# A change to a kernel

A Trainium2 kernel in raw Bass. Each change is traced through the code before it is run; then its result is given, and at the end why.

## The inputs

From the reference program:

~~~python
kernel_name = 'mk_gnn_resnorm_d2_gnn_r8_a61ec8'
~~~

The reference program's inputs, by name, type and shape:

~~~text
x: float32 [384, 1024]
src: int32 [6528]
dst: int32 [6528]
edge_type_5: int32 [6528]
L0_gnn_edge_type_weights: float32 [4]
L0_gnn_wq: float32 [1024, 1024]
L0_gnn_bq: float32 [1024]
L0_gnn_wk: float32 [1024, 1024]
L0_gnn_bk: float32 [1024]
L0_gnn_wv: float32 [1024, 1024]
L0_gnn_bv: float32 [1024]
L0_gnn_wiq: float32 [1024, 1024]
L0_gnn_biq: float32 [1024]
L0_gnn_wik: float32 [1024, 1024]
L0_gnn_bik: float32 [1024]
L0_gnn_wiv: float32 [1024, 1024]
L0_gnn_biv: float32 [1024]
L0_gnn_wo: float32 [1024, 1024]
L0_gnn_bo: float32 [1024]
L1_gnn_rms_w: float32 [1024]
L1_gnn_W_down: float32 [1024, 256]
L1_gnn_Wl: float32 [256, 256]
L1_gnn_Wr: float32 [256, 256]
L1_gnn_att: float32 [4, 64]
L1_gnn_W_up: float32 [256, 1024]
~~~

## The kernel

This version passes the check below. Parts that the changes do not touch are left out, as marked.

~~~python
from contextlib import ExitStack
import numpy as np
import concourse.bass as bass
from concourse import mybir
F32 = mybir.dt.float32
F32R = mybir.dt.float32r
I32 = mybir.dt.int32
U32 = mybir.dt.uint32
BF16 = mybir.dt.bfloat16
ALU = mybir.AluOpType
ACT = mybir.ActivationFunctionType
AX = mybir.AxisListType
P = 128
N = 384
NT = N // P
F = 1024
FT = F // P
H0, D0 = 16, 64
SCALE0 = 1.0 / 8.0
H1, D1 = 4, 64
HID = H1 * D1
HG = HID + H1
E = 6528
# ... lines 24 to 29 stand in the diff
EPS_LN = 1e-5
# ... lines 31 to 36 stand in the diff
FT_ORDER = [6, 7, 0, 1, 2, 3, 4, 5]
BQ, BK, BV, BIQ, BIK, RMSW = range(6)
def evac_number(g):
    if g < V2_:
        return g
# ... lines 42 to 48 stand in the diff
            return ctx.enter_context(nc.sbuf_tensor(name, shape, dt))
        def sem(name):
# ... lines 51 to 57 stand in the diff
        w_hi = sb("w_hi", [P, RING, F], F32R)
        w_lo = sb("w_lo", [P, RING, F], F32R)
        xn = sb("xn", [P, NT, F], F32)
        colv = sb("colv", [P, 6, FT], F32)
        ident = sb("ident", [P, P], F32)
        ident_r = sb("ident_r", [P, P], F32R)
        later_mask = sb("later_mask", [P, P], BF16)
# ... lines 65 to 67 left out
        w4 = sb("w4", [P, 4], F32)
        sp = sb("sp", [P, 4, 4], F32)
        ints = sb("ints", [P, 3, ET], I32)
# ... lines 71 to 73 left out
        key0 = sb("key0", [P, ET], F32)
        key1 = sb("key1", [P, ET], F32)
        wedge = sb("wedge", [P, ET], F32)
        wtmp = sb("wtmp", [P, ET], F32)
        same = sb("same", [P, ET], F32)
        later = sb("later", [P, ET], F32)
        keep = sb("keep", [P, ET], F32)
# ... lines 81 to 88 stand in the diff
        stats = sb("stats", [P, NT, 2, 6], F32)
        mv = sb("mv", [P, NT, 2], F32)
        st1 = sb("st1", [P, NT, 8], F32)
        count = sb("count", [P, NT, N], F32)
        score_e = sb("score_e", [P, GT * (EG + 1), H1], F32)
        g_att = sb("g_att", [P, NT, 2 * H1], F32)
        m1 = sb("m1", [P, NT, 4, H1], F32)
        K = 1024
# ... lines 97 to 99 left out
        def at(name, offset, shape, dt):
            return nc.alloc_sbuf_tensor_at(name, shape, dt, offset=base + offset)
        xT_hi = at("xT_hi", 0, [P, FT, N], F32R)
        xT_lo = at("xT_lo", 12 * K, [P, FT, N], F32R)
# ... lines 104 to 109 left out
        v2_hi = at("v2_hi", 72 * K, [P, NT, F], F32R)
        v2_lo = at("v2_lo", 84 * K, [P, NT, F], F32R)
        q2_hi = at("q2_hi", 96 * K, [P, 2, N], F32R)
        q2_lo = at("q2_lo", 99 * K, [P, 2, N], F32R)
        s_buf = at("s_buf", 102 * K, [P, 2, NT, N], F32)
        pt_hi = at("pt_hi", 111 * K, [P, 2, NT, N], F32R)
# ... lines 116 to 125 stand in the diff
        o2_hi = at("o2_hi", 0, [P, 2, N], F32R)
        o2_lo = at("o2_lo", 3 * K, [P, 2, N], F32R)
        b_hi = at("b_hi", 24 * K, [P, FT, N], F32R)
        b_lo = at("b_lo", 36 * K, [P, FT, N], F32R)
        src_row = at("src_row", 48 * K, [P, E], I32)
# ... lines 131 to 134 left out
        z_buf = at("z_buf", 116 * K, [P, 2, GT, HID], F32)
        za_buf = at("za_buf", 122 * K, [P, 2, GT, HID], F32)
        att_row = at("att_row", 134 * K, [P, HID], F32)
        sc0 = at("sc0", 24 * K, [P, NT, N * H1], F32)
        sc1 = at("sc1", 42 * K, [P, NT, N * H1], F32)
# ... lines 140 to 146 stand in the diff
        bo_loaded = sem("bo_loaded")
        att_loaded = sem("att_loaded")
        w_loaded = [sem(f"w_loaded{i}") for i in range(RAW)]
        w_hi_ready = sem("w_hi_ready")
        w_lo_ready = sem("w_lo_ready")
        xhi_ready = sem("xhi_ready")
        xlo_ready = sem("xlo_ready")
        evac_hi = sem("evac_hi")
        evac_lo = sem("evac_lo")
        proj_done = sem("proj_done")
        v2_done = sem("v2_done")
        v2_sum = sem("v2_sum")
        v2_hi_ready = sem("v2_hi_ready")
        v2_lo_ready = sem("v2_lo_ready")
        consts = sem("consts")
        ident_ready = sem("ident_ready")
        pool_step = sem("pool_step")
        keys_ready = sem("keys_ready")
        softplus_in = sem("softplus_in")
        act_step = sem("act_step")
# ... lines 167 to 176 stand in the diff
        xb_ready = sem("xb_ready")
        dve_step = sem("dve_step")
        qk_done = sem("qk_done")
        s_ready = sem("s_ready")
        exp_done = sem("exp_done")
# ... lines 182 to 222 left out
        def tile_ahead(h):
            return 1 if h == 0 else h // 2 + 1 if h % 2 == 1 and 1 < h < H0 - 1 else None
        def rows(h):
            return slice(64 * (h % 2), 64 * (h % 2) + 64)
        def xT_raw_sum(i):
# ... lines 228 to 234 stand in the diff
                eng.wait_ge(out0_done, 2 * NT)
            elif g == LR:
                eng.wait_ge(lr_done, NT)
            else:
                eng.wait_ge(proj_done, evac_number(g) + 1)
        @block.sync
        def _(eng):
            def load_chunk(g):
                if g >= RAW:
# ... lines 244 to 258 stand in the diff
                if g == DOWN + 1:
                    eng.wait_ge(av_done, H0)
                    eng.dma_start(src_row[:], srcL.partition_broadcast(P)).then_inc(rows_loaded, 16)
                    eng.dma_start(dst_row[:], dstL.partition_broadcast(P)).then_inc(rows_loaded, 16)
                    eng.wait_ge(xb_ready, 1)
                    eng.dma_start(att_row[:], att.partition_broadcast(P)).then_inc(att_loaded, 16)
            for i in range(2):
                eng.wait_ge(score_put[i], 16 * ((ET + NT + 1 - i) // 2))
            eng.wait_ge(msg_done, GT * (EG + 1))
# ... lines 268 to 270 left out
                       .then_inc(scores_loaded[r], 16)
            for r in range(NT):
                eng.wait_ge(x2_ready, r + 1)
                eng.dma_start(out[r * P:(r + 1) * P, :], xn[:, r, :]).then_inc(stored, 16)
# ... lines 275 to 286 stand in the diff
            eng.iota(node_id[:], pattern=[[P, NT]], base=0, channel_multiplier=1,
                     allow_small_or_imprecise_dtypes=True)
            eng.iota(dump_row[:], pattern=[[0, 1]], base=NN, channel_multiplier=1,
                     allow_small_or_imprecise_dtypes=True)
            for r in range(NT):
                eng.iota(self_idx[:, r:r + 1], pattern=[[0, 1]], base=r * P * (N + 1), channel_multiplier=N + 1)
            eng.wait_ge(pool_step, 3)
            eng.affine_select(out=ident[:], in_=ident[:], compare_op=ALU.not_equal, fill=1.0,
                              base=0, pattern=[[-1, P]], channel_multiplier=1).then_inc(consts, 1)
            eng.affine_select(out=later_mask[:], in_=later_mask[:], compare_op=ALU.is_ge, fill=1.0,
# ... lines 297 to 332 stand in the diff
                ins = eng.tensor_tensor(xn[:, r, :], xn[:, r, :], bias_row[:], ALU.add)
            ins.then_inc(xb_ready, 1)
            for t in range(NT + ET):
                if t % GT == 0:
                    eng.wait_ge(score_ready, t // GT + 1)
# ... lines 338 to 343 left out
        def _(eng):
            def split(g):
                if g >= CHUNKS:
                    return
                eng.wait_ge(w_loaded[g % RAW], 16 * (g // RAW + 1))
                if g >= RING:
                    wait_used(eng, g - RING)
                eng.activation(w_hi[:, g % RING, :], w_raw[:, g % RAW, :], ACT.Copy).then_inc(w_hi_ready, 1)
            def evac(g, dst, bias):
# ... lines 353 to 382 stand in the diff
            for g in range(Q0, Q2_):
                split(g + AHEAD)
                evac(g, a_hi[:, g - Q0, :], colv[:, BQ, g - Q0:g - Q0 + 1])
            split(Q2_ + AHEAD)
            evac(Q2_, q2_hi[:, 0, :], colv[:, BIQ, 0:1])
            def out_hi(k):
                eng.wait_ge(av_done, k + 1)
                eng.activation(oT_hi[rows(k), k // 2, :], bank[7][rows(k), 0:N], ACT.Copy).then_inc(oT_hi_ready, 1)
            def prob_hi(k, i):
                c = NT * k + i
                eng.wait_ge(t_done, c + 1)
                eng.activation(pt_hi[:, k % 2, i, :], bank[5 + c % 2][:, 0:N], ACT.Copy).then_inc(pt_hi_ready, 1)
            def exponential(h, r):
                eng.wait_ge(s_ready, NT * h + r + 1)
                eng.activation(s_buf[:, h % 2, r, :], s_buf[:, h % 2, r, :], ACT.Exp, scale=-1.0,
                               bias=neg_max[:, h, r:r + 1], accum_out=row_sum[:, h, r:r + 1]).then_inc(exp_done, 1)
            for h in range(H0 + 1):
# ... lines 400 to 406 left out
                if h >= 1:
                    prob_hi(h - 1, 2)
                if h < H0:
                    exponential(h, 1)
# ... lines 411 to 419 stand in the diff
            for r in range(NT):
                eng.wait_ge(var_ready, r + 1)
                eng.activation(st1[:, r, 2:4], st1[:, r, 0:2], ACT.Sqrt).then_inc(std_ready, 1)
            split(DOWN)
            split(DOWN + 1)
            for n, ft in enumerate(FT_ORDER):
                eng.wait_ge(bt_done, n + 1)
                eng.activation(b_hi[:, ft, :], bank[ft][:, 0:N], ACT.Copy, scale=colv[:, RMSW, ft:ft + 1]).then_inc(b_hi_ready, 1)
            split(LR)
            split(UP)
            for f in range(2):
                eng.wait_ge(proj_done, evac_number(DOWN + f) + 1)
                eng.activation(h_hi[:, f, :], bank[6 + f][:, 0:N], ACT.Copy).then_inc(evac_hi, 1)
# ... lines 433 to 440 left out
            for g in range(EG + 1):
                for i in range(GT):
                    eng.wait_ge(msg_done, GT * g + i + 1)
# ... lines 444 to 452 left out
            def normalise1(r):
                eng.wait_ge(sum1_ready, r + 1)
                for h in range(H1):
                    eng.activation(p1[:, r, h, :], p1[:, r, h, :], ACT.Copy, scale=m1[:, r, 3, h:h + 1]).then_inc(p1_ready, 1)
# ... lines 457 to 462 left out
            for h in range(H1 + 1):
                if h < H1:
                    for i in range(NT):
# ... lines 466 to 469 left out
                        eng.activation(at_hi[:, h % 2, i, :], bank[c % 4][:, 0:N], ACT.Copy).then_inc(at_hi_ready, 1)
                if h >= 1:
                    k = h - 1
                    eng.wait_ge(av1_done, k + 1)
                    eng.activation(o2_hi[rows(k), k // 2, :], bank[6 + k % 2][rows(k), 0:N], ACT.Copy).then_inc(o2_hi_ready, 1)
# ... lines 475 to 478 left out
        def _(eng):
            steps = [0]
            def link(ins):
                steps[0] += 1
                ins.then_inc(dve_step, 1)
                eng.wait_ge(dve_step, steps[0])
            def split(g):
                if g >= CHUNKS:
                    return
                eng.wait_ge(w_hi_ready, g + 1)
                eng.tensor_tensor(w_lo[:, g % RING, :], w_raw[:, g % RAW, :], w_hi[:, g % RING, :].bitcast(F32),
                                  ALU.subtract).then_inc(w_lo_ready, 1)
            def evac(g, dst, hi, bias):
                n = evac_number(g)
                eng.wait_ge(evac_hi, n + 1)
                eng.scalar_tensor_tensor(out=dst, in0=bank[n % 2][:, 0:N], scalar=bias, in1=hi.bitcast(F32),
                                         op0=ALU.add, op1=ALU.subtract).then_inc(evac_lo, 1)
            def dedupe(j):
                if j >= EG:
                    return
# ... lines 499 to 520 stand in the diff
            eng.scalar_tensor_tensor(out=key0[:], in0=srcf[:], scalar=float(N), in1=dstf[:], op0=ALU.mult,
                                     op1=ALU.add).then_inc(keys_ready, 1)
            link(eng.scalar_tensor_tensor(out=key1[:], in0=dstf[:], scalar=float(N), in1=srcf[:], op0=ALU.mult,
                                          op1=ALU.add))
            eng.scalar_tensor_tensor(out=sp[:, 0, :], in0=w4[:], scalar=-1.0, in1=w4[:], op0=ALU.mult,
                                     op1=ALU.max).then_inc(softplus_in, 1)
# ... lines 527 to 532 stand in the diff
            link(eng.tensor_scalar(sp[:, 2, :], sp[:, 3, :], 1.0 / SCALE0, None, ALU.mult))
            link(eng.tensor_scalar(init_mask[:], diag[:], -FAR, FAR, ALU.mult, ALU.add))
            eng.scalar_tensor_tensor(out=init_mask[:], in0=diag[:], scalar=sp[:, 2, 3:4], in1=init_mask[:],
                                     op0=ALU.mult, op1=ALU.add).then_inc(init_ready, 1)
# ... lines 537 to 542 left out
            for g in range(V0, V2_):
                split(g + AHEAD)
                if g > V0:
                    dedupe(g - V0 - 1)
                evac(g, a_lo[:, g - V0, :], a_hi[:, g - V0, :], colv[:, BV, g - V0:g - V0 + 1])
# ... lines 548 to 579 stand in the diff
                                  oT_hi[rows(k), k // 2, :].bitcast(F32), ALU.subtract).then_inc(oT_lo_ready, 1)
            def prob_lo(k, i):
                c = NT * k + i
                eng.wait_ge(pt_hi_ready, c + 1)
                eng.tensor_tensor(pt_lo[:, k % 2, i, :], bank[5 + c % 2][:, 0:N], pt_hi[:, k % 2, i, :].bitcast(F32),
                                  ALU.subtract).then_inc(pt_lo_ready, 1)
            def score(h, r):
                eng.wait_ge(qk_done, NT * h + r + 1)
                eng.tensor_tensor_reduce(s_buf[:, h % 2, r, :], bank[2 + r][:, 0:N], mask[:, r, :], -SCALE0,
                                         -FAR, ALU.add, ALU.min, neg_max[:, h, r:r + 1]).then_inc(s_ready, 1)
            for h in range(H0 + 1):
# ... lines 591 to 596 left out
                if h >= 1:
                    prob_lo(h - 1, 1)
                if h < H0:
                    score(h, 1)
# ... lines 601 to 610 stand in the diff
                    for r in range(NT):
# ... lines 612 to 621 stand in the diff
            def residual(r, done):
                for c in range(2):
                    eng.wait_ge(done, 2 * r + c + 1)
                    s = slice(512 * c, 512 * c + 512)
                    link(eng.tensor_tensor(xn[:, r, s], bank[2 * r + c], xn[:, r, s], ALU.add))
                    ins = eng.bn_stats(stats[:, r, c, :], xn[:, r, s])
# ... lines 628 to 630 left out
            for r in range(NT):
                residual(r, out0_done)
                link(eng.tensor_scalar(st1[:, r, 0:1], mv[:, r, 1:2], EPS_LN, None, ALU.add))
                eng.scalar_tensor_tensor(out=st1[:, r, 1:2], in0=st1[:, r, 0:1], scalar=EPS_RMS, in1=mv[:, r, 1:2],
                                         op0=ALU.mult, op1=ALU.add).then_inc(var_ready, 1)
# ... lines 636 to 641 left out
            def onehots(g):
                if g >= EG:
                    return
                if g >= 2:
                    eng.wait_ge(msg_done, GT * g)
                for s, row in enumerate((src_row, dst_row)):
                    for r in range(NT):
                        ins = eng.tensor_scalar(onehot[:, g % 2, NT * s + r, :], row[:, GT * P * g:GT * P * (g + 1)],
                                                node_id[:, r:r + 1], None, ALU.is_equal)
                ins.then_inc(onehot_ready, 1)
            for n, ft in enumerate(FT_ORDER):
                eng.wait_ge(b_hi_ready, n + 1)
                eng.scalar_tensor_tensor(out=b_lo[:, ft, :], in0=bank[ft][:, 0:N], scalar=colv[:, RMSW, ft:ft + 1],
                                         in1=b_hi[:, ft, :].bitcast(F32), op0=ALU.mult, op1=ALU.subtract) \
                   .then_inc(b_lo_ready, 1)
            split(LR)
            for f in range(2):
# ... lines 659 to 665 stand in the diff
                link(eng.tensor_tensor(za_buf[:, 0, 0:2, :], bank[2 + r].rearrange("p (s f) -> p s f", s=2),
                                       att_row[:].unsqueeze(1).to_broadcast([P, 2, HID]), ALU.mult))
                eng.tensor_reduce(g_att[:, r, :], za_buf[:, 0, 0:2, :].rearrange("p s (h d) -> p (s h) d", h=H1),
                                  AX.X, ALU.add).then_inc(g_ready, 1)
# ... lines 670 to 672 left out
                eng.tensor_tensor(lr_lo[:, r, :, HID:HG], g_att[:, r, :].rearrange("p (s h) -> p s h", s=2),
                                  lr_hi[:, r, :, HID:HG].bitcast(F32), ALU.subtract).then_inc(lr_lo_ready, 1)
# ... lines 675 to 681 left out
            for g in range(EG + 1):
                if g >= 1:
                    onehots(g + 1)
                eng.wait_ge(z_ready, GT * (g + 1))
                ins = eng.tensor_tensor(za_buf[:, g % 2, :, :], z_buf[:, g % 2, :, :],
                                        att_row[:].unsqueeze(1).to_broadcast([P, GT, HID]), ALU.mult)
                ins.then_inc(z_used, 1)
# ... lines 689 to 695 left out
            def maxima1(r):
# ... lines 697 to 699 left out
                eng.tensor_scalar(m1[:, r, 1, :], m1[:, r, 0, :], -1.0, None, ALU.mult).then_inc(max1_ready, 1)
            def sums1(r):
                for h in range(H1):
                    eng.wait_ge(exp1_done, H1 * r + h + 1)
                    ins = eng.tensor_tensor_reduce(p1[:, r, h, :], p1[:, r, h, :], count[:, r, :], 1.0, 0.0,
# ... lines 705 to 715 left out
            for h in range(H1 + 1):
                if h < H1:
                    for i in range(NT):
                        c = NT * h + i
                        eng.wait_ge(at_hi_ready, c + 1)
                        eng.tensor_tensor(at_lo[:, h % 2, i, :], bank[c % 4][:, 0:N], at_hi[:, h % 2, i, :].bitcast(F32),
                                          ALU.subtract).then_inc(at_lo_ready, 1)
                if h >= 1:
                    k = h - 1
                    eng.wait_ge(o2_hi_ready, k + 1)
                    eng.tensor_tensor(o2_lo[rows(k), k // 2, :], bank[6 + k % 2][rows(k), 0:N],
                                      o2_hi[rows(k), k // 2, :].bitcast(F32), ALU.subtract).then_inc(o2_lo_ready, 1)
            for r in range(NT):
                residual(r, up_done)
                eng.tensor_scalar(st1[:, r, 0:1], mv[:, r, 1:2], EPS_LN, None, ALU.add).then_inc(var_ready, 1)
                eng.wait_ge(std_ready, NT + r + 1)
                link(eng.reciprocal(st1[:, r, 4:5], st1[:, r, 2:3]))
                eng.tensor_scalar(xn[:, r, :], xn[:, r, :], mv[:, r, 0:1], st1[:, r, 4:5], ALU.subtract,
                                  ALU.mult).then_inc(x2_ready, 1)
        @block.tensor
        def _(eng):
# ... lines 737 to 749 left out
            def project(g, src, kts, inputs_evac=None):
                b = bank[evac_number(g) % 2][:, 0:N]
                for kt in kts:
                    if inputs_evac is not None:
                        eng.wait_ge(evac_lo, inputs_evac + kt + 1)
                    mm = product(b, chunk(g, slice(kt * P, kt * P + P)), (src[0][:, kt, :], src[1][:, kt, :]),
                                 kt == 0, kt == FT - 1)
                if kts[-1] == FT - 1:
                    mm.then_inc(proj_done, 1)
            def keyrows(j):
                if j >= EG:
                    return
                if j >= 2:
                    eng.wait_ge(idx_ready, j - 1)
                for i in range(GT):
                    t = GT * j + i
                    mm = eng.matmul(bank[6 + j % 2][:, P * i:P * i + P], key0[:, t:t + 1].to_broadcast([P, P]), ident[:],
                                    start=True, stop=True)
                mm.then_inc(keyrow_ready, 1)
            every = list(range(FT))
            for g in range(V0, V2_):
# ... lines 771 to 785 stand in the diff
                wait_chunk(g)
                for r in range(NT):
# ... lines 788 to 795 stand in the diff
                    eng.wait_ge(v2_sum, g - K0 + 1)
# ... lines 797 to 802 stand in the diff
                project(g, (a_hi, a_lo), every, evac_number(K0) if g == K2_ else None)
            for g in range(Q0, Q2_):
                wait_chunk(g)
                free_bank(g)
                project(g, (xT_hi, xT_lo), every)
            wait_chunk(Q2_)
            free_bank(Q2_)
            project(Q2_, (a_hi, a_lo), every, evac_number(Q0))
            eng.wait_ge(v2_lo_ready, 6)
            eng.wait_ge(idx_ready, EG)
            def scores(h):
                t = h // 2
                eng.wait_ge(evac_lo, evac_number(Q2_) + t + 1)
# ... lines 816 to 821 left out
            def turn(k, i):
# ... lines 823 to 827 left out
                for r in range(NT):
                    mm = eng.transpose(bank[5 + c % 2][:, r * P:r * P + P], s_buf[:, k % 2, r, i * P:i * P + P], ident[:])
                mm.then_inc(t_done, 1)
            def weigh(k):
# ... lines 832 to 834 left out
                for i in range(NT):
                    eng.wait_ge(pt_lo_ready, NT * k + i + 1)
                    mm = product(bank[7][:, 0:N], (v2_hi[:, i, c], v2_lo[:, i, c]),
                                 (pt_hi[:, k % 2, i, :], pt_lo[:, k % 2, i, :]), i == 0, i == NT - 1)
                mm.then_inc(av_done, 1)
            def output_part(kt, r, halves=range(2)):
                a = (oT_hi[:, kt, r * P:r * P + P], oT_lo[:, kt, r * P:r * P + P])
                for c in halves:
                    mm = product(bank[2 * r + c], a, chunk(O0 + kt, slice(512 * c, 512 * c + 512)), kt == 0, kt == FT - 1)
                return mm
            for h in range(H0 + 1):
# ... lines 846 to 852 left out
                if h == 0:
                    wait_chunk(Q2_ + 1)
                    free_bank(Q2_ + 1)
                    project(Q2_ + 1, (a_hi, a_lo), every)
                elif 2 <= h < H0 - 2:
                    t = h // 2 + 1
                    if h % 2 == 0:
                        wait_chunk(Q2_ + t)
# ... lines 861 to 864 left out
                if h == H0 - 1:
                    for kt in range(RING):
                        wait_chunk(O0 + kt)
                        output_part(kt, 0)
            for kt in range(RING):
                for r in range(1, NT):
                    mm = output_part(kt, r)
                mm.then_inc(out0_part, 1)
            for r in range(NT):
                for c in range(2):
                    for kt in range(RING, FT):
                        if r == 0 and c == 0:
                            wait_chunk(O0 + kt)
                            eng.wait_ge(oT_lo_ready, 2 * kt + 2)
                        mm = output_part(kt, r, [c])
                    mm.then_inc(out0_done, 1)
            for ready, tiles in ((1, [(0, 6), (0, 7), (0, 0), (0, 1)]),
# ... lines 882 to 884 left out
                for r, ft in tiles:
                    mm = eng.transpose(bank[ft][:, r * P:r * P + P], xs[:, r, ft * P:ft * P + P], ident[:])
# ... lines 887 to 890 left out
            for n, kt in enumerate(FT_ORDER):
                for f in range(2):
                    eng.wait_ge(b_lo_ready, min(n + 1 + f, FT))
                    mm = product(bank[6 + f][:, 0:N], chunk(DOWN + f, slice(kt * P, kt * P + P)),
                                 (b_hi[:, kt, :], b_lo[:, kt, :]), n == 0, n == FT - 1)
                    if n == FT - 1:
                        mm.then_inc(proj_done, 1)
            wait_chunk(LR)
            eng.wait_ge(b_lo_ready, FT)
            for r in range(NT):
                for f in range(2):
                    eng.wait_ge(evac_lo, evac_number(DOWN) + f + 1)
                    mm = product(bank[2 + r], (h_hi[:, f, r * P:r * P + P], h_lo[:, f, r * P:r * P + P]),
                                 chunk(LR, slice(512 * f, 512 * f + 512)), f == 0, f == 1)
                mm.then_inc(lr_done, 1)
            eng.wait_ge(ident_ready, 1)
            for g in range(EG + 1):
                if g >= 1:
                    eng.wait_ge(onehot_ready, g)
                for i in range(GT):
# ... lines 911 to 921 left out
                    for n, (hot, s, r) in enumerate(parts):
                        eng.matmul(b, hot, lr_hi[:, r, s, :], start=(n == 0), stop=False)
                        mm = eng.matmul(b, hot, lr_lo[:, r, s, :], start=False, stop=(n == len(parts) - 1))
                    mm.then_inc(msg_done, 1)
            for h in range(H1 + 1):
                if h < H1:
                    eng.wait_ge(p1_ready, H1 * (NT - 1) + h + 1)
                    for i in range(NT):
# ... lines 930 to 932 left out
                        for r in range(NT):
                            mm = eng.transpose(bank[c % 4][:, r * P:r * P + P], p1[:, r, h, i * P:i * P + P], ident[:])
                        mm.then_inc(t1_done, 1)
                if h >= 1:
# ... lines 937 to 940 left out
                    for i in range(NT):
                        eng.wait_ge(at_lo_ready, NT * k + i + 1)
                        mm = product(bank[6 + k % 2][:, 0:N], (lr_hi[:, i, 0, c], lr_lo[:, i, 0, c]),
                                     (at_hi[:, k % 2, i, :], at_lo[:, k % 2, i, :]), i == 0, i == NT - 1)
                    mm.then_inc(av1_done, 1)
            wait_chunk(UP + 1)
            eng.wait_ge(o2_lo_ready, H1)
            for r in range(NT):
                for c in range(2):
                    for f in range(2):
                        mm = product(bank[2 * r + c], (o2_hi[:, f, r * P:r * P + P], o2_lo[:, f, r * P:r * P + P]),
                                     chunk(UP + f, slice(512 * c, 512 * c + 512)), f == 0, f == 1)
                    mm.then_inc(up_done, 1)
def kernel(**inputs):
# ... lines 955 to 965 left out
    w_stream = np.concatenate([
# ... lines 967 to 970 left out
    vectors = [g0["bq"], g0["bk"], g0["bv"], g0["biq"], g0["bik"], g1["rms_w"]]
    arrays = {
        "w_stream": w_stream,
        "xT": a["x"].T.reshape(FT, P, N).transpose(1, 0, 2),
# ... lines 975 to 982 stand in the diff
    args = [nc.dram_tensor(f"in_{k}", v.shape, mybir.dt.from_np(v.dtype), kind="ExternalInput").ap()
            for k, v in arrays.items()]
    out = nc.dram_tensor("out_x", (N, F), F32, kind="ExternalOutput").ap()
    gnn(nc, *args, out)
    got = run_bass_kernel_spmd(nc, [{f"in_{k}": v for k, v in arrays.items()}], core_ids=[0])
    return got.results[0]["out_x"]
~~~

## The check

Each version is built for the chip and then run in the instruction-level simulator with its race detector on. The run must end, and the outputs must be finite and agree with the reference within bounds. A version can fail by a data race, a semaphore race, a deadlock, NaN or inf, wrong values, a read of memory that it has not written, or a refusal by the build. The simulator fills memory that was never written with NaN and refuses most reads of bytes that still belong to an earlier tile.

## Change 1, to the kernel above

~~~diff
--- before.py
+++ after.py
@@ -24,6 +24,8 @@
 ET = E // P
 GT = 3
 EG = ET // GT
+MASK_TILES = 26
+MASK_LAG = 13
 NN = N * N
 FAR = -2.0e37
 SLOPE = 0.2
@@ -31,6 +33,7 @@
 EPS_RMS = 1e-6
 EPS_DEN = 1e-16
 V0, V2_, K0, K2_, Q0, Q2_, O0, DOWN, LR, UP, CHUNKS = 0, 8, 16, 24, 32, 40, 48, 56, 58, 59, 61
+XP = 4
 RAW = 3
 RING = 4
 AHEAD = 3
@@ -42,7 +45,7 @@
     if g < O0:
         return g - 8
     return 40 + g - DOWN
-def gnn(nc, w_stream, xT, x, cols, biv, bo, etw, att, srcP, dstP, typP, srcL, dstL, out):
+def gnn(nc, w_stream, xT, x, cols, biv, bo, etw, att, edges, srcL, dstL, out):
     ctx = ExitStack()
     with ctx:
         def sb(name, shape, dt):
@@ -51,7 +54,7 @@
             return ctx.enter_context(nc.semaphore(name))
         psum = ctx.enter_context(nc.psum_tensor("psum", [P, 8, 512], F32))
         bank = [psum[:, i, :] for i in range(8)]
-        tab_mask = nc.dram_tensor("tab_mask", [NN + P, 1], F32, kind="Internal").ap()
+        tab_mask = [nc.dram_tensor(f"tab_mask{i}", [NN + P, 1], F32, kind="Internal").ap() for i in range(2)]
         tab_count = nc.dram_tensor("tab_count", [NN + P, 1], F32, kind="Internal").ap()
         tab_score = [nc.dram_tensor(f"tab_score{i}", [NN + P, H1], F32, kind="Internal").ap() for i in range(2)]
         w_raw = sb("w_raw", [P, RAW, F], F32)
@@ -81,8 +84,6 @@
         gap = sb("gap", [P, 2, ET], F32)
         idx0 = sb("idx0", [P, ET], I32)
         idx1 = sb("idx1", [P, ET], I32)
-        eq = sb("eq", [P, GT, P], BF16)
-        eql = sb("eql", [P, GT, P], BF16)
         neg_max = sb("neg_max", [P, H0, NT], F32)
         row_sum = sb("row_sum", [P, H0, NT], F32)
         inv_sum = sb("inv_sum", [P, H0, NT], F32)
@@ -116,10 +117,14 @@
         pt_lo = at("pt_lo", 120 * K, [P, 2, NT, N], F32R)
         mask = at("mask", 129 * K, [P, NT, N], F32)
         bias_row = at("bias_row", 134 * K, [P, F], F32)
+        eq = at("eq", 96 * K, [P, 2, GT, P], BF16)
+        eql = at("eql", 98 * K, [P, GT, P], BF16)
+        eq_copy = at("eq_copy", 99 * K, [P, 2, GT, P], BF16)
         xT_raw = at("xT_raw", 102 * K, [P, FT, N], F32)
         diag = at("diag", 114 * K, [P, NT, N], F32)
         init_mask = at("init_mask", 119 * K, [P, NT, N], F32)
         far = at("far", 48 * K, [P, NN * H1 // P], F32)
+        mask_more = at("mask_more", 102 * K, [P, NT, N], F32)
         onehot = at("onehot", 0, [P, 2, 2 * NT, GT * P], F32R)
         h_hi = at("h_hi", 18 * K, [P, 2, N], F32R)
         h_lo = at("h_lo", 21 * K, [P, 2, N], F32R)
@@ -140,7 +145,7 @@
         p1 = at("p1", 60 * K, [P, NT, H1, N], F32)
         at_hi = at("at_hi", 78 * K, [P, 2, NT, N], F32R)
         at_lo = at("at_lo", 87 * K, [P, 2, NT, N], F32R)
-        x_loaded = [sem(f"x_loaded{i}") for i in range(2)]
+        x_loaded = [sem(f"x_loaded{i}") for i in range(XP)]
         xn_loaded = sem("xn_loaded")
         small_loaded = sem("small_loaded")
         biv_loaded = sem("biv_loaded")
@@ -167,10 +172,15 @@
         softplus_log = sem("softplus_log")
         wsp_ready = sem("wsp_ready")
         keyrow_ready = sem("keyrow_ready")
+        eq_ready = sem("eq_ready")
+        same_ready = sem("same_ready")
         idx_ready = sem("idx_ready")
         init_ready = sem("init_ready")
+        far_ready = sem("far_ready")
         tab_filled = sem("tab_filled")
-        mask_put = sem("mask_put")
+        count_filled = sem("count_filled")
+        score_filled = sem("score_filled")
+        mask_put = [sem(f"mask_put{i}") for i in range(2)]
         count_put = sem("count_put")
         mask_loaded = sem("mask_loaded")
         count_loaded = sem("count_loaded")
@@ -228,7 +238,7 @@
             return xT_raw[:].rearrange("p k n -> p (k n)")[:, 512 * i:512 * i + 512]
         def wait_used(eng, g):
             if V2_ <= g < K0:
-                eng.wait_ge(v2_done, g - V2_ + 1)
+                eng.wait_ge(v2_done, g - V2_ + 1 if g < K0 - 1 else FT + NT - 1)
             elif O0 <= g < O0 + RING:
                 eng.wait_ge(out0_part, g - O0 + 1)
             elif O0 + RING <= g < DOWN:
@@ -244,15 +254,30 @@
                     eng.wait_ge(w_hi_ready, g - RAW + 1)
                     eng.wait_ge(w_lo_ready, g - RAW + 1)
                 eng.dma_start(w_raw[:, g % RAW, :], w_stream[g]).then_inc(w_loaded[g % RAW], 16)
-            for c in range(2):
-                eng.dma_start(xT_raw[:, 4 * c:4 * c + 4, :], xT[:, 4 * c:4 * c + 4, :]).then_inc(x_loaded[c], 16)
+            for c in range(XP):
+                s = slice(2 * c, 2 * c + 2)
+                eng.dma_start(xT_raw[:, s, :], xT[:, s, :]).then_inc(x_loaded[c], 16)
                 if c == 0:
                     load_chunk(0)
+                    eng.dma_start(ints[:], edges).then_inc(small_loaded, 16)
+                    eng.dma_start(w4[:], etw.partition_broadcast(P)).then_inc(small_loaded, 16)
+                    eng.dma_start(colv[:], cols).then_inc(small_loaded, 16)
             load_chunk(1)
             for g in range(2, CHUNKS):
                 if g == V2_ + 1:
                     eng.dma_start(bias_row[:], biv.partition_broadcast(P)).then_inc(biv_loaded, 16)
-                if g == K0 + 4:
+                if g == V2_ + 2:
+                    eng.wait_ge(consts, 3)
+                    eng.dma_start(tab_count[0:NN, :].rearrange("(r p m) o -> p r (m o)", p=P, m=N), diag[:]) \
+                       .then_inc(count_filled, 16)
+                    eng.dma_start(tab_count[NN:NN + P, :], diag[:, 0, 0:1]).then_inc(count_filled, 16)
+                if V2_ + 4 <= g < V2_ + 6:
+                    eng.wait_ge(far_ready, 1)
+                    eng.dma_start(tab_score[g - V2_ - 4][0:NN, :].rearrange("(p m) h -> p (m h)", p=P), far[:]) \
+                       .then_inc(score_filled, 16)
+                if g == V2_ + 6:
+                    eng.dma_start(xn[:], x.rearrange("(r p) f -> p r f", p=P)).then_inc(xn_loaded, 16)
+                if g == Q0:
                     eng.wait_ge(v2_sum, 6)
                     eng.dma_start(bias_row[:], bo.partition_broadcast(P)).then_inc(bo_loaded, 16)
                 load_chunk(g)
@@ -275,12 +300,6 @@
             eng.wait_ge(stored, 16 * NT)
         @block.gpsimd
         def _(eng):
-            eng.dma_start(ints[:, 0, :], srcP).then_inc(small_loaded, 16)
-            eng.dma_start(ints[:, 1, :], dstP).then_inc(small_loaded, 16)
-            eng.dma_start(ints[:, 2, :], typP).then_inc(small_loaded, 16)
-            eng.dma_start(w4[:], etw.partition_broadcast(P)).then_inc(small_loaded, 16)
-            eng.dma_start(colv[:], cols).then_inc(small_loaded, 16)
-            eng.dma_start(xn[:], x.rearrange("(r p) f -> p r f", p=P)).then_inc(xn_loaded, 16)
             eng.memset(ident[:], 0.0).then_inc(pool_step, 1)
             eng.memset(later_mask[:], 0.0).then_inc(pool_step, 1)
             eng.memset(diag[:], 0.0).then_inc(pool_step, 1)
@@ -297,36 +316,43 @@
                               base=0, pattern=[[-1, P]], channel_multiplier=1).then_inc(consts, 1)
             eng.affine_select(out=diag[:], in_=diag[:], compare_op=ALU.not_equal, fill=1.0,
                               base=0, pattern=[[P, NT], [-1, N]], channel_multiplier=1).then_inc(consts, 1)
-            eng.memset(far[:], FAR).then_inc(pool_step, 1)
+            eng.memset(far[:, 0:NN // P], FAR).then_inc(pool_step, 1)
             eng.wait_ge(pool_step, 4)
+            eng.wait_ge(consts, 3)
+            eng.dma_start(tab_mask[1][0:NN, :].rearrange("(p m) o -> p (m o)", p=P), far[:, 0:NN // P]) \
+               .then_inc(tab_filled, 16)
+            eng.memset(far[:, NN // P:], FAR).then_inc(far_ready, 1)
             eng.wait_ge(init_ready, 1)
-            eng.wait_ge(consts, 3)
-            eng.dma_start(tab_mask[0:NN, :].rearrange("(r p m) o -> p r (m o)", p=P, m=N), init_mask[:]) \
+            eng.dma_start(tab_mask[0][0:NN, :].rearrange("(r p m) o -> p r (m o)", p=P, m=N), init_mask[:]) \
                .then_inc(tab_filled, 16)
-            eng.dma_start(tab_count[0:NN, :].rearrange("(r p m) o -> p r (m o)", p=P, m=N), diag[:]) \
-               .then_inc(tab_filled, 16)
-            eng.dma_start(tab_count[NN:NN + P, :], diag[:, 0, 0:1]).then_inc(tab_filled, 16)
-            for i in range(2):
-                eng.dma_start(tab_score[i][0:NN, :].rearrange("(p m) h -> p (m h)", p=P), far[:]) \
-                   .then_inc(tab_filled, 16)
-            eng.wait_ge(tab_filled, 80)
+            eng.wait_ge(tab_filled, 32)
+            for step in range(MASK_LAG + ET - MASK_TILES):
+                for i, t in enumerate((step, MASK_TILES + step - MASK_LAG)):
+                    first, end = (0, MASK_TILES) if i == 0 else (MASK_TILES, ET)
+                    if not first <= t < end:
+                        continue
+                    eng.wait_ge(idx_ready, t // GT + 1)
+                    if t > first:
+                        eng.wait_ge(mask_put[i], 16 * (t - first))
+                    eng.indirect_dma_start(tab_mask[i], bass.IndirectOffsetOnAxis(ap=idx0[:, t:t + 1].bitcast(U32), axis=0),
+                                           wedge[:, t:t + 1], None).then_inc(mask_put[i], 16)
+            eng.wait_ge(mask_put[0], 16 * MASK_TILES)
+            eng.wait_ge(mask_put[1], 16 * (ET - MASK_TILES))
+            eng.wait_ge(v2_lo_ready, 6)
+            for i, dst in enumerate((mask, mask_more)):
+                eng.dma_start(dst[:], tab_mask[i][0:NN, :].rearrange("(r p m) o -> p r (m o)", p=P, m=N)) \
+                   .then_inc(mask_loaded, 16)
+            eng.wait_ge(count_filled, 32)
+            eng.wait_ge(same_ready, EG)
             for t in range(ET):
-                if t % GT == 0:
-                    eng.wait_ge(idx_ready, t // GT + 1)
-                if t >= 1:
-                    eng.wait_ge(mask_put, 16 * t)
-                eng.indirect_dma_start(tab_mask, bass.IndirectOffsetOnAxis(ap=idx0[:, t:t + 1].bitcast(U32), axis=0),
-                                       wedge[:, t:t + 1], None).then_inc(mask_put, 16)
                 if t >= 1:
                     eng.wait_ge(count_put, 16 * t)
                 eng.indirect_dma_start(tab_count, bass.IndirectOffsetOnAxis(ap=idx1[:, t:t + 1].bitcast(U32), axis=0),
                                        same[:, t:t + 1], None, compute_op=ALU.add).then_inc(count_put, 16)
-            eng.wait_ge(mask_put, 16 * ET)
-            eng.dma_start(mask[:], tab_mask[0:NN, :].rearrange("(r p m) o -> p r (m o)", p=P, m=N)) \
-               .then_inc(mask_loaded, 16)
             eng.wait_ge(count_put, 16 * ET)
             eng.dma_start(count[:], tab_count[0:NN, :].rearrange("(r p m) o -> p r (m o)", p=P, m=N)) \
                .then_inc(count_loaded, 16)
+            eng.wait_ge(score_filled, 32)
             eng.wait_ge(xn_loaded, 16)
             eng.wait_ge(bo_loaded, 16)
             for r in range(NT):
@@ -353,30 +379,45 @@
                 n = evac_number(g)
                 eng.wait_ge(proj_done, n + 1)
                 eng.activation(dst, bank[n % 2][:, 0:N], ACT.Identity, bias=bias).then_inc(evac_hi, 1)
-            for c in range(2):
+            def count_same(j):
+                eng.wait_ge(eq_ready, j + 1)
+                if j >= 2:
+                    eng.wait_ge(same_ready, j - 1)
+                for i in range(GT):
+                    t = GT * j + i
+                    ins = eng.activation(eq_copy[:, j % 2, i, :], eq[:, j % 2, i, :], ACT.Copy, accum_out=same[:, t:t + 1])
+                ins.then_inc(same_ready, 1)
+            for c in range(XP):
+                s = slice(2 * c, 2 * c + 2)
                 eng.wait_ge(x_loaded[c], 16)
-                eng.activation(xT_hi[:, 4 * c:4 * c + 4, :], xT_raw[:, 4 * c:4 * c + 4, :], ACT.Copy).then_inc(xhi_ready, 1)
-                split(c)
-            for g in range(2, AHEAD):
+                eng.activation(xT_hi[:, s, :], xT_raw[:, s, :], ACT.Copy).then_inc(xhi_ready, 1)
+                if c == 0:
+                    split(0)
+            for g in range(1, AHEAD):
                 split(g)
             eng.wait_ge(softplus_in, 1)
             eng.activation(sp[:, 1, :], sp[:, 0, :], ACT.Exp, scale=-1.0).then_inc(act_step, 1)
             eng.wait_ge(act_step, 1)
             eng.activation(sp[:, 2, :], sp[:, 1, :], ACT.Ln, bias=1.0).then_inc(softplus_log, 1)
-            eng.wait_ge(small_loaded, 80)
+            eng.wait_ge(small_loaded, 48)
             for g in range(V0, V2_):
                 split(g + AHEAD)
                 evac(g, a_hi[:, g - V0, :], colv[:, BV, g - V0:g - V0 + 1])
+                if g > V0:
+                    count_same(g - V0 - 1)
             for g in range(V2_, K0):
                 split(g + AHEAD)
-            for i in range(6):
-                eng.wait_ge(v2_sum, i + 1)
-                r, c = divmod(i, 2)
-                eng.activation(v2_hi[:, r, 512 * c:512 * c + 512], xT_raw_sum(i), ACT.Copy).then_inc(v2_hi_ready, 1)
-            for g in range(K0, K2_):
+                count_same(g - V0 - 1)
+            for i, g in enumerate(range(K0, K2_)):
                 split(g + AHEAD)
+                if i < 6:
+                    eng.wait_ge(v2_sum, i + 1)
+                    r, c = divmod(i, 2)
+                    eng.activation(v2_hi[:, r, 512 * c:512 * c + 512], xT_raw_sum(i), ACT.Copy).then_inc(v2_hi_ready, 1)
                 evac(g, a_hi[:, g - K0, :], colv[:, BK, g - K0:g - K0 + 1])
-            eng.wait_ge(tab_filled, 80)
+                if g - V0 - 1 < EG:
+                    count_same(g - V0 - 1)
+            eng.wait_ge(score_filled, 32)
             for g in range(K2_, Q0):
                 split(g + AHEAD)
                 evac(g, k2_hi[:, g - K2_, :], colv[:, BIK, g - K2_:g - K2_ + 1])
@@ -411,9 +452,8 @@
                     exponential(h, 2)
                 if (t := tile_ahead(h)) is not None:
                     evac(Q2_ + t, q2_hi[:, t % 2, :], colv[:, BIQ, t:t + 1])
-                    split(Q2_ + t + AHEAD)
-                if h == H0 - 2:
-                    split(O0 + RING - 1)
+                if h % 2 == 0 and h < H0:
+                    split(Q2_ + h // 2 + 1 + AHEAD)
             out_hi(H0 - 1)
             for g in range(O0 + RING, DOWN):
                 split(g)
@@ -499,22 +539,27 @@
                 s = slice(GT * j, GT * j + GT)
                 b = bank[6 + j % 2][:, 0:GT * P].rearrange("p (t e) -> p t e", t=GT)
                 eng.wait_ge(keyrow_ready, j + 1)
-                link(eng.tensor_tensor(eq[:], b, key0[:, s].unsqueeze(2).to_broadcast([P, GT, P]), ALU.is_equal))
-                link(eng.tensor_tensor(eql[:], eq[:], later_mask[:].unsqueeze(1).to_broadcast([P, GT, P]), ALU.mult))
-                eng.tensor_reduce(same[:, s], eq[:], AX.X, ALU.add)
+                if j >= 2:
+                    eng.wait_ge(same_ready, j - 1)
+                eng.tensor_tensor(eq[:, j % 2, :, :], b, key0[:, s].unsqueeze(2).to_broadcast([P, GT, P]),
+                                  ALU.is_equal).then_inc(eq_ready, 1)
+                eng.wait_ge(eq_ready, j + 1)
+                link(eng.tensor_tensor(eql[:], eq[:, j % 2, :, :], later_mask[:].unsqueeze(1).to_broadcast([P, GT, P]),
+                                       ALU.mult))
                 link(eng.tensor_reduce(later[:, s], eql[:], AX.X, ALU.add))
                 link(eng.tensor_scalar(keep[:, s], later[:, s], 0.0, None, ALU.is_equal))
                 eng.tensor_tensor(gap[:, 0, s], gap[:, 0, s], keep[:, s], ALU.mult)
                 link(eng.tensor_tensor(gap[:, 1, s], gap[:, 1, s], keep[:, s], ALU.mult))
                 eng.tensor_scalar(idx0[:, s], gap[:, 0, s], dump_row[:, 0:1], None, ALU.add)
                 eng.tensor_scalar(idx1[:, s], gap[:, 1, s], dump_row[:, 0:1], None, ALU.add).then_inc(idx_ready, 1)
-            for c in range(2):
+            for c in range(XP):
+                s = slice(2 * c, 2 * c + 2)
                 eng.wait_ge(xhi_ready, c + 1)
-                eng.tensor_tensor(xT_lo[:, 4 * c:4 * c + 4, :], xT_raw[:, 4 * c:4 * c + 4, :],
-                                  xT_hi[:, 4 * c:4 * c + 4, :].bitcast(F32), ALU.subtract).then_inc(xlo_ready, 1)
+                eng.tensor_tensor(xT_lo[:, s, :], xT_raw[:, s, :], xT_hi[:, s, :].bitcast(F32),
+                                  ALU.subtract).then_inc(xlo_ready, 1)
                 if c == 0:
                     split(0)
-            eng.wait_ge(small_loaded, 80)
+            eng.wait_ge(small_loaded, 48)
             eng.tensor_copy(srcf[:], ints[:, 0, :])
             eng.tensor_copy(dstf[:], ints[:, 1, :])
             link(eng.tensor_copy(typf[:], ints[:, 2, :]))
@@ -527,6 +572,7 @@
             for g in range(1, AHEAD):
                 split(g)
             eng.wait_ge(consts, 3)
+            eng.tensor_copy(ident_r[:], ident[:]).then_inc(ident_ready, 1)
             eng.wait_ge(softplus_log, 1)
             link(eng.scalar_tensor_tensor(out=sp[:, 3, :], in0=w4[:], scalar=0.0, in1=sp[:, 2, :], op0=ALU.max,
                                           op1=ALU.add))
@@ -548,32 +594,43 @@
             for g in range(V2_, K0):
                 split(g + AHEAD)
                 dedupe(g - V0 - 1)
-            eng.wait_ge(v2_done, FT)
-            eng.wait_ge(biv_loaded, 16)
-            for i in range(6):
+            def v2_add(i):
                 r, c = divmod(i, 2)
-                eng.tensor_tensor(xT_raw_sum(i), bank[i], bias_row[:, 512 * c:512 * c + 512], ALU.add) \
-                   .then_inc(v2_sum, 1)
-            for i in range(6):
+                eng.wait_ge(v2_done, FT + r)
+                eng.tensor_tensor(xT_raw_sum(i), bank[i], bias_row[:, 512 * c:512 * c + 512], ALU.add).then_inc(v2_sum, 1)
+            def v2_low(i):
                 r, c = divmod(i, 2)
                 eng.wait_ge(v2_hi_ready, i + 1)
                 eng.tensor_tensor(v2_lo[:, r, 512 * c:512 * c + 512], xT_raw_sum(i),
                                   v2_hi[:, r, 512 * c:512 * c + 512].bitcast(F32), ALU.subtract).then_inc(v2_lo_ready, 1)
-            dedupe(EG - 2)
-            dedupe(EG - 1)
-            for g in range(K0, K2_):
+            eng.wait_ge(biv_loaded, 16)
+            v2_add(0)
+            v2_add(1)
+            for i, g in enumerate(range(K0, K2_)):
                 split(g + AHEAD)
+                dedupe(g - V0 - 1)
+                if i + 2 < 6:
+                    v2_add(i + 2)
+                if 1 <= i <= 6:
+                    v2_low(i - 1)
                 evac(g, a_lo[:, g - K0, :], a_hi[:, g - K0, :], colv[:, BK, g - K0:g - K0 + 1])
-            eng.wait_ge(tab_filled, 80)
+            eng.wait_ge(score_filled, 32)
             for g in range(K2_, Q0):
                 split(g + AHEAD)
                 evac(g, k2_lo[:, g - K2_, :], k2_hi[:, g - K2_, :], colv[:, BIK, g - K2_:g - K2_ + 1])
             for g in range(Q0, Q2_):
                 split(g + AHEAD)
                 evac(g, a_lo[:, g - Q0, :], a_hi[:, g - Q0, :], colv[:, BQ, g - Q0:g - Q0 + 1])
+                if Q2_ - NT <= g:
+                    r = g - Q2_ + NT
+                    eng.wait_ge(mask_loaded, 32)
+                    link(eng.scalar_tensor_tensor(out=mask[:, r, :], in0=mask_more[:, r, :], scalar=FAR, in1=mask[:, r, :],
+                                                  op0=ALU.is_equal, op1=ALU.mult))
+                    link(eng.scalar_tensor_tensor(out=mask_more[:, r, :], in0=mask_more[:, r, :], scalar=FAR,
+                                                  in1=mask_more[:, r, :], op0=ALU.not_equal, op1=ALU.mult))
+                    link(eng.tensor_tensor(mask[:, r, :], mask[:, r, :], mask_more[:, r, :], ALU.add))
             split(Q2_ + AHEAD)
             evac(Q2_, q2_lo[:, 0, :], q2_hi[:, 0, :], colv[:, BIQ, 0:1])
-            eng.wait_ge(mask_loaded, 16)
             def out_lo(k):
                 eng.wait_ge(oT_hi_ready, k + 1)
                 eng.tensor_tensor(oT_lo[rows(k), k // 2, :], bank[7][rows(k), 0:N],
@@ -601,10 +658,6 @@
                     score(h, 2)
                 if h >= 1:
                     prob_lo(h - 1, 2)
-                if (t := tile_ahead(h)) is not None:
-                    evac(Q2_ + t, q2_lo[:, t % 2, :], q2_hi[:, t % 2, :], colv[:, BIQ, t:t + 1])
-                    if h > 0:
-                        split(Q2_ + t + AHEAD)
                 if h < H0:
                     eng.wait_ge(exp_done, NT * (h + 1))
                     link(eng.reciprocal(inv_sum[:, h, :], row_sum[:, h, :]))
@@ -612,10 +665,10 @@
                         ins = eng.tensor_scalar(s_buf[:, h % 2, r, :], s_buf[:, h % 2, r, :], inv_sum[:, h, r:r + 1],
                                                 None, ALU.mult)
                     ins.then_inc(p_ready, 1)
-                if h == 0:
-                    split(Q2_ + tile_ahead(0) + AHEAD)
-                if h == H0 - 2:
-                    split(O0 + RING - 1)
+                if (t := tile_ahead(h)) is not None:
+                    evac(Q2_ + t, q2_lo[:, t % 2, :], q2_hi[:, t % 2, :], colv[:, BIQ, t:t + 1])
+                if h % 2 == 0 and h < H0:
+                    split(Q2_ + h // 2 + 1 + AHEAD)
             out_lo(H0 - 1)
             for g in range(O0 + RING, DOWN):
                 split(g)
@@ -659,7 +712,6 @@
                 eng.wait_ge(evac_hi, evac_number(DOWN + f) + 1)
                 eng.tensor_tensor(h_lo[:, f, :], bank[6 + f][:, 0:N], h_hi[:, f, :].bitcast(F32),
                                   ALU.subtract).then_inc(evac_lo, 1)
-            eng.tensor_copy(ident_r[:], ident[:]).then_inc(ident_ready, 1)
             eng.wait_ge(att_loaded, 16)
             for r in range(NT):
                 eng.wait_ge(lr_hi_ready, 2 * r + 1)
@@ -771,15 +823,14 @@
                 wait_chunk(g)
                 free_bank(g)
                 if g == V0:
-                    for c in range(2):
+                    for c in range(XP):
                         eng.wait_ge(xlo_ready, c + 1)
-                        project(g, (xT_hi, xT_lo), every[4 * c:4 * c + 4])
+                        project(g, (xT_hi, xT_lo), every[2 * c:2 * c + 2])
                     eng.wait_ge(keys_ready, 1)
                     eng.wait_ge(consts, 1)
-                    keyrows(0)
                 else:
                     project(g, (xT_hi, xT_lo), every)
-                keyrows(g - V0 + 1)
+                keyrows(g - V0)
             eng.wait_ge(evac_lo, FT)
             for g in range(V2_, K0):
                 kt = g - V2_
@@ -788,8 +839,9 @@
                     a = (a_hi[:, kt, r * P:r * P + P], a_lo[:, kt, r * P:r * P + P])
                     for c in range(2):
                         mm = product(bank[2 * r + c], a, chunk(g, slice(512 * c, 512 * c + 512)), kt == 0, kt == FT - 1)
-                mm.then_inc(v2_done, 1)
-                keyrows(g - V0 + 1)
+                    if g == K0 - 1 or r == NT - 1:
+                        mm.then_inc(v2_done, 1)
+                keyrows(g - V0)
             for g in range(K0, K2_):
                 wait_chunk(g)
                 if g < K0 + 2:
@@ -797,6 +849,7 @@
                 else:
                     free_bank(g)
                 project(g, (xT_hi, xT_lo), every)
+                keyrows(g - V0)
             for g in range(K2_, Q0):
                 wait_chunk(g)
                 free_bank(g)
@@ -975,8 +1028,8 @@
         "x": a["x"],
         "cols": np.stack([v.reshape(FT, P).T for v in vectors], axis=1),
         "biv": g0["biv"], "bo": g0["bo"], "etw": g0["edge_type_weights"], "att": g1["att"].reshape(-1),
-        "srcP": a["src"][:E].reshape(ET, P).T, "dstP": a["dst"][:E].reshape(ET, P).T,
-        "typP": a["edge_type_5"].reshape(ET, P).T, "srcL": a["src"], "dstL": a["dst"],
+        "edges": np.stack([v[:E].reshape(ET, P).T for v in (a["src"], a["dst"], a["edge_type_5"])], axis=1),
+        "srcL": a["src"], "dstL": a["dst"],
     }
     arrays = {k: np.ascontiguousarray(v) for k, v in arrays.items()}
     nc = bacc.Bacc("TRN2", target_bir_lowering=False, num_devices=1)
~~~

### Trace

1. The diff in order:
   - Constants `MASK_TILES=26`, `MASK_LAG=13`, `XP=4`; `tab_mask` becomes two DRAM tables.
   - `eq`, `eql`, `eq_copy` placed at 96, 98, 99 K; `mask_more` at 102 K.
   - New semaphores `eq_ready`, `same_ready`, `far_ready`, `count_filled`, `score_filled`, `mask_put[2]`; `wait_used` for the last V2 chunk.
   - Sync: x in four pieces, `edges` in one load, count and score fills, `xn`, later `bo`.
   - Pool: `far` filled in two parts, two mask scatter streams, then counts.
   - Scalar: `count_same`, `v2_hi` interleaved with K.
   - Vector: `eq` doubled, `v2_add`/`v2_low`, mask merge, evac and split moved, `ident_r` early.
   - Tensor: `keyrows(g - V0)`, finer `v2_done`.
   - Host: `edges` array.

2. Do the loads match? `edges` stacks three [128,51] arrays on axis 1, giving [128,3,51], the shape of `ints`. Three DMAs give `small_loaded` 48, the awaited value. The four x pieces cover kt 0-1, 2-3, 4-5, 6-7, and Tensor waits `xlo_ready` c+1 for each. Closed.

3. `v2_done`: chunks 8 to 14 give 7; chunk 15 increments after r=0,1,2, giving 8, 9, 10. `v2_add` waits `FT + r` = 8, 9, 10; `wait_used` for chunk 15 waits 10. Both match.

4. Can the K phase deadlock? Vector does sums 1 and 2 before the loop. At i=0 it runs split(19), dedupe(15), sum 3, evac. Scalar at i=0 runs split(19), v2_hi(0), evac, count_same(15). `keyrows(15)` was issued at g=15, and its `idx_ready >= 14` comes from dedupe(13). `keyrows(16)` is at g=16, needs 15, which dedupe(14) gave in the V2 phase. Vector at i=1 runs v2_low(0), needing `v2_hi_ready` 1 from Scalar i=0; at i=6 it needs 6 from Scalar i=5. dedupe(16) runs at g=17 and waits `same_ready` 15, from count_same(14) in the V2 phase. No cycle.

5. Do the aliased `eq` buffers collide? `eq` is 2*3*128*2 = 1536 bytes, 96 to 97.5 K; `eql` 768 bytes at 98 K; `eq_copy` 1536 bytes at 99 K. `q2_hi` is first written at Q2_. Scalar writes it after `proj_done` of that chunk, whose operands need `evac_lo` from Vector issued after dedupe(16). `q2_lo` waits `evac_hi`, raised after count_same. Vector waits `eq_ready` before reading `eq`, and both writers of a slot at j>=2 wait `same_ready` j-1. Closed.

6. Mask scatter loop: 13+51-26 = 38 steps. Step 0 scatters t=0; step 13 scatters 13 and 26; step 25 scatters 25 and 38; step 37 scatters 50. Each stream waits 16 times its earlier count on its own semaphore, ending at 416 and 400. Later tiles must win: the merge takes table 1 where it is not FAR, else table 0, and uses finite products with zero. Values hold provided no edge weight equals FAR. `mask_more` (102 to 106.5 K) overlays the V2 sums, and Pool waits `v2_lo_ready` 6 first; Vector waits `mask_loaded` 32 before merging.

7. The attention splits are 44, 45, ... 51 at h=0, 2, ... 14. At h=4, chunk 46 waits use of 42, projected at h=2 and 3. At h=14, chunk 51 waits use of 47, finished at h=13. Both engines use the same order. Moving the Vector evac behind `exp_done` is harmless, because Scalar issues exponential(h,2) before its own evac.

8. Which waits left with `tab_filled >= 80`? It guarded Scalar and Vector before the K2 evacuations, covering every fill. Now both wait `score_filled >= 32`. `far` at 48 K takes 147456*4/128*4 = 18432 bytes, 48 to 66 K. The placements of `k2_hi` and `k2_lo` are in left-out lines. The printed layout leaves only 24 to 72 K for `a_hi`, `a_lo`, `k2_hi`, `k2_lo` at 12 K each. The a buffers are evacuated with no fill wait, so the K2 buffers are those that share `far`'s bytes.

9. Readers of `far`: the two score DMAs on sync, counted by `score_filled`, and the new Pool DMA `tab_mask[1][0:NN, :] ... far[:, 0:NN // P]`, counted by `tab_filled`. The latter reads 1152 floats, 48 to 52.5 K. Does `score_filled` imply it has finished? The score DMAs wait `far_ready`, raised by `eng.memset(far[:, NN // P:], FAR)`. That memset follows only the issue of the Pool DMA, with no wait for its completion. The Trainium skill's DMA page says DMAs through one engine or queue are unordered in completion, and that only the completion semaphore orders them.

10. Is there an indirect path? `tab_filled >= 32` is awaited by Pool alone. What Pool releases afterwards is `mask_put` (Pool only), `mask_loaded` (Vector at g=37, after K2 at 24 to 31), then count and residual semaphores, later still. Scalar's write of K2 tiles at g=24 therefore has no edge from the Pool DMA's read of those bytes. The old wait for 80 supplied it.

11. The same question for `diag`, 114 to 118.5 K, under `pt_hi`, 111 to 120 K. The count fills now read `diag` on sync and raise `count_filled`. Only Pool waits it, after issuing the mask loads that raise `mask_loaded`. Scalar's first `pt_hi` write descends from `mask_loaded`, not `count_filled`. Score fills come later on the same queue, which the same page says is no completion order. A second unordered pair. `init_mask` is safe: Pool waits `tab_filled` 32 before anything leading to `mask_loaded`.

12. Weighing: counts, loops and merged values hold, and the deadlock checks close. The two overlays lost their completion edges: `far` against the K2 evacuation, met first, and `diag` against `pt_hi`. In time both DMAs probably end long before the overwrites, so values would survive. A detector that follows ordering should report the pair on every schedule. The forecast is a data race, with some chance that it goes unreported because of the long time gap.

Verdict before the run: it fails with a data race (chance of passing: 30 in 100).

### Result

The version failed with a data race.

~~~text
RaceCondition: Single-core race (core 0)
WRITE(k2_hi_55) without proper synchronization with prior op READ(far_72) that updates tab_filled to 16, but this WRITE only waited on tab_filled >= 0. The prior op is SDMA packets on SWDGE queue 0 (qPoolDynamic) engines 0,1,2,3,4,5,6,7,8,9,10,11,12,13,14,15 (#0 on engine 0).
Prior Instruction I-336 :  PL DMACopy wait:S[consts]>=3 out=[dt.float32@tab_mask1_set:[[1152, 128], [1, 1152]]] in=[dt.float32@far_72_set:[[4608, 128], [1, 1152]]] queue=qPoolDynamic mode=Copy oob_is_err=True cce_op=AluOpType.bypass single_packet=False ant_dge_precooked=False  update:S[tab_filled]+=16
Current Instruction I-1268 : ACT Activation wait:S[proj_done]>=17 out=[dt.float32r@k2_hi_55_set:[[3072, 128], [1, 384]]] in=[dt.float32@psum_set:[[4096, 128], [1, 384]], dt.float32@colv_set+32:[[48, 128], [1, 1]], 1, 0] func=ActivationFunctionType.Identity  update:S[evac_hi]++1
~~~

## Trying a fix

Steps 9 and 10 found this pair: I-336 reads `far` into `tab_mask1` and raises `tab_filled` to 16, while Scalar's `k2_hi` write I-1268 is ordered after no `tab_filled` count. Scalar needs the full 32. Step 11's `diag` reads likewise need `count_filled` 32 before `pt_hi`.

~~~diff
--- before.py
+++ after.py
@@ -419,4 +419,6 @@
                     count_same(g - V0 - 1)
             eng.wait_ge(score_filled, 32)
+            eng.wait_ge(tab_filled, 32)
+            eng.wait_ge(count_filled, 32)
             for g in range(K2_, Q0):
                 split(g + AHEAD)
~~~

Scalar now passes both mask fills and both `diag` reads before it writes `k2_hi` or, later, `pt_hi`. Vector's `k2_lo` writes follow through `evac_hi`. Each semaphore totals exactly 32, so no partial count is trusted. All four DMAs depend only on early constants, `init_ready` and sync's earlier chunks, so a new deadlock is unlikely. The remaining risk is a hidden race over another overlay or a value fault in the mask merge. Chance of passing: 82 in 100.

The patched version passed the check.

The race on `far` is gone; the patched version was not run on a chip. `tab_filled` 32 on Scalar cures it. The `count_filled` wait adds more order than needed: the `diag` reads do not "likewise need `count_filled` 32", since `score_filled` 32 already covers them. Pool could instead wait for `tab_filled` 16 before the memset that raises `far_ready`; that form was not run.

## Why change 1 failed

The rule comes from the DMA page of the Trainium skill: that a DMA was issued does not show that its reads are done, while a wait for the full count of its completion semaphore does.

Before the change `far` was read only by the score fills, and `eng.wait_ge(tab_filled, 80)` stood on both Scalar and Vector before K2, so every reader was counted.

By the skill page the pair is unordered on a chip too. A late DMA would put projection values into `tab_mask[1]`. The long gap makes that unlikely in practice; not run.

The trace in hindsight. The forecast before the change was right; steps 8 to 10 reached the reported pair. Step 8 inferred the K2 placement from left-out lines, and the message confirms `k2_hi`.

Step 11 is false where it calls the count fills and `pt_hi` "a second unordered pair". The count fills precede the score fills on one sync queue. Within one ring a later packet's write comes after an earlier packet's read, and the increment of `score_filled` is such a write. All these copies have 128 partitions on both sides, so by the skill's DMA page each uses all 16 engines, and the full 32, which Scalar awaits, follows every read of `diag`. The page's denial of FIFO completion concerns earlier writes, or a later DMA on fewer engines; within one queue of one engine it does place an earlier read before a later descriptor's completion. Hence step 12's "lost their completion edges" fails for `diag`. For `far`, that phrase and step 10's "The old wait for 80 supplied it" are inexact: the Pool DMA that reads `far` is new in this change, so it never had an edge to lose. The message names `far` only, and the patched version adds both waits together.

To carry over. When a combined fill semaphore is split, or a buffer gains a DMA reader, list every reader of that buffer. Check that each engine overwriting its bytes is ordered after each reader's full completion count, or after that of a later DMA that uses every ring the reader used. A semaphore raised when the DMA was merely issued is not enough.
